# A change to a kernel

A Trainium2 kernel in Tile for eight cores. Each change is traced through the code before it is run; then its result is given, and at the end why.

## The inputs

From the reference program:

~~~python
kernel_name = 'mk_prb_d1_jaxref_r8_5d4ddb'
_drawn_inputs = setup_float32
def setup_float32(seed: int=0):
    np.random.seed(seed)
    _w = jnp.asarray
    def _L0_attn_setup():
        import jax, jax.numpy as jnp
        import numpy as np
        B, S, D = (2, 256, 128)
        H, DH = (16, 64)
        SCALE = DH ** (-0.5)
        key = jax.random.key(0)
        ks = jax.random.split(key, 5)
        def w(k, shape):
            return jax.random.normal(k, shape, dtype=jnp.float32) * 0.02
        return {'x': jax.random.normal(ks[0], (B, S, D), dtype=jnp.float32), 'Wq': w(ks[1], (D, H * DH)), 'Wk': w(ks[2], (D, H * DH)), 'Wv': w(ks[3], (D, H * DH)), 'Wo': w(ks[4], (H * DH, D)), 'bo': jnp.zeros((D,), dtype=jnp.float32)}
    _L0_attn_in = _L0_attn_setup()
    def _L0_ffn_setup():
        import jax, jax.numpy as jnp
        import numpy as np
        B, T, D, E = (4, 128, 128, 8)
        HD = 4 * D
        key = jax.random.key(0)
        k1, k2, k3, k4 = jax.random.split(key, 4)
        std = 0.5 * D ** (-0.5)
        bound = 3.0 ** 0.5 * std
        x = jax.random.normal(k1, (B, T, D), dtype=jnp.float32)
        router_w = jax.random.normal(k2, (E, D), dtype=jnp.float32) * 0.02
        expert_fc = jax.random.uniform(k3, (E, D, HD), dtype=jnp.float32, minval=-bound, maxval=bound)
        expert_proj = jax.random.normal(k4, (E, D, HD), dtype=jnp.float32) * 0.02
        return {'x': x, 'router_w': router_w, 'expert_fc': expert_fc, 'expert_proj': expert_proj}
    _L0_ffn_in = _L0_ffn_setup()
    _d = {'L0_attn_x': _L0_attn_in['x'], 'L0_attn_Wq': _L0_attn_in['Wq'], 'L0_attn_Wk': _L0_attn_in['Wk'], 'L0_attn_Wv': _L0_attn_in['Wv'], 'L0_attn_Wo': _L0_attn_in['Wo'], 'L0_attn_bo': _L0_attn_in['bo'], 'L0_ffn_router_w': _L0_ffn_in['router_w'], 'L0_ffn_expert_fc': _L0_ffn_in['expert_fc'], 'L0_ffn_expert_proj': _L0_ffn_in['expert_proj']}
    _x0 = _d['L0_attn_x']
    _d['L0_attn_x'] = jax.random.normal(jax.random.fold_in(jax.random.key(0), 1), (1, 2048, 128), dtype=_x0.dtype)
    del _x0
    return _d
def setup_float32(seed=0):
    import zlib
    import numpy as np
    out = dict(_drawn_inputs(seed))
    spreads = {'L0_attn_bo': (0.0, 0.316)}
    factors = {'L0_attn_Wq': 8.0, 'L0_attn_Wk': 8.0, 'L0_attn_Wv': 8.0, 'L0_attn_Wo': 8.0}
    for name, (base, spread) in spreads.items():
        noise = np.random.default_rng([zlib.crc32(name.encode()), seed]).standard_normal(out[name].shape)
        drawn = base * np.exp(spread * noise) if base else spread * noise
        out[name] = jnp.asarray(drawn.astype(out[name].dtype))
    for name, factor in factors.items():
        out[name] = (out[name] * factor).astype(out[name].dtype)
    return out
def setup_inputs():
    return {k: jnp.asarray(v).astype(jnp.bfloat16) for k, v in setup_float32(0).items()}
~~~

## The kernel

This version passes the check below.

~~~python
from contextlib import ExitStack
import concourse.bass as bass
from concourse import mybir
from concourse.masks import make_identity
BF = mybir.dt.bfloat16
F32 = mybir.dt.float32
ALU = mybir.AluOpType
ACTF = mybir.ActivationFunctionType
AX = mybir.AxisListType
ENG = mybir.EngineType
CORES = ("core_a", "core_b", "hbm")
GROUP = [list(range(8))]
LIMIT = 64.0
def input_shard_spec():
    return {
        "L0_attn_x": (None, CORES, None),
        "L0_attn_Wq": (None, CORES),
        "L0_attn_Wk": (None, CORES),
        "L0_attn_Wv": (None, CORES),
        "L0_ffn_expert_proj": (CORES, None, None),
    }
def sync_dep(tc, later, earlier, why):
    tc.add_manual_dep(later.ins, earlier.ins.name,
                      mybir.DependencyInfo(mybir.DependencyClass.Sync, mybir.DependencyReason.DATA), reason=why)
def kernel(tc, ins, outs):
    nc = tc.nc
    out = outs[0]
    x, wq, wk, wv = (ins["L0_attn_" + n] for n in ("x", "Wq", "Wk", "Wv"))
    wo, bo = ins["L0_attn_Wo"], ins["L0_attn_bo"]
    rw, fc, proj = (ins["L0_ffn_" + n] for n in ("router_w", "expert_fc", "expert_proj"))
    with tc.sbuf_pool(name="const", bufs=1) as cp, tc.sbuf_pool(name="work", bufs=2) as wp, \
            tc.sbuf_pool(name="pp", bufs=9) as pp, \
            tc.psum_pool(name="ps", bufs=2) as ps, tc.psum_pool(name="pb", bufs=2) as pb, tc.psum_pool(name="pa", bufs=1) as pa, \
            tc.manual_schedule(engines={ENG.PE, ENG.Activation, ENG.DVE, ENG.SP, ENG.Pool}), ExitStack() as stack:
        def C(shape, dt, name):
            return cp.tile(shape, dt, name=name)
        def S():
            return ps.tile([128, 2, 512], F32, name="S", tag="S")
        def B(dt=F32):
            return pb.tile([128, 512 if dt == F32 else 1024], dt, name="B", tag="B")
        exchange = []
        def post(key, last, dst, src, **pattern):
            cc, sems, shared = exchange[-1]
            if key not in shared:
                shared[key] = [next(sems), 0, []]
            entry = shared[key]
            entry[1] += cc.remote_dma_broadcast_einops(dst, src, remote_sem=entry[0], **pattern)
            entry[2].append(dst)
            if last:
                cc.wait_inc(entry[0], entry[1], acquire=entry[2])
        def gather(key, dst, src, last=True):
            post(key, last, dst, src, repeat="R p f -> S p R f")
        def alltoall(key, dst, src, last=True):
            post(key, last, dst, src, rearrange="R p S f -> S p R f")
        xt = [C([128, 128], BF, f"xt{t}") for t in range(2)]
        wk_s, wq_s, wv_s = C([128, 128], BF, "wk_s"), C([128, 128], BF, "wq_s"), C([128, 128], BF, "wv_s")
        nc.sync.dma_start(out=xt[0][:], in_=x[0, 0:128])
        nc.gpsimd.dma_start(out=wk_s[:], in_=wk[:, :])
        nc.sync.dma_start(out=xt[1][:], in_=x[0, 128:256])
        nc.sync.dma_start(out=wq_s[:], in_=wq[:, :])
        nc.sync.dma_start(out=wv_s[:], in_=wv[:, :])
        rw_s = C([8, 128], BF, "rw_s")
        nc.sync.dma_start(out=rw_s[:], in_=rw[:, :])
        pj_s = C([128, 512], BF, "pj_s")
        nc.sync.dma_start(out=pj_s[:], in_=proj[0])
        eps = C([128, 1], F32, "eps")
        nc.vector.memset(eps[:], 1e-5)
        warm = wp.tile([128, 1], F32, name="warm")
        nc.scalar.activation(warm[:], eps[:], ACTF.Sqrt)
        acc = [pa.tile([128, 512], F32, name=f"acc{i}") for i in range(2)]
        zero = C([128, 512], BF, "zero")
        nc.vector.memset(zero[:], 0.0)
        def spin(n, w=512):
            for _ in range(n):
                nc.tensor.matmul(acc[1][:, 0:w], lhsT=zero[:, 0:128], rhs=zero[:, 0:w], start=True, stop=True)
        spin(6)
        ident = C([128, 128], BF, "ident")
        make_identity(nc, ident[:])
        ones = C([128, 128], BF, "ones")
        nc.gpsimd.memset(ones[:], 1.0)
        iota8 = C([128, 8], F32, "iota8")
        nc.gpsimd.iota(iota8[:], pattern=[[1, 8]], base=0, channel_multiplier=0,
                       allow_small_or_imprecise_dtypes=True)
        v1 = C([128, 16, 2, 65], BF, "v1")
        nc.gpsimd.memset(v1[:, :, :, 64:65], 1.0)
        xall = [C([128, 8, 32 * nb], BF, f"xall{g}") for g, nb in enumerate((1, 3, 4))]
        pjt = C([128, 8, 512], BF, "pjt")
        kT = C([128, 2048], BF, "kT")
        qT = C([128, 8, 256], BF, "qT")
        otr = [C([128, 8, 128], BF, f"otr{t}") for t in range(2)]
        yall = [C([128, 8, 128], BF, f"yall{t}") for t in range(2)]
        accf = C([128, 2, 128], F32, "accf")
        og = [C([128, 8, 128], BF, f"og{u}") for u in range(2)]
        rest = C([128, 2, 8, 32], BF, "rest")
        ksq, qsq = C([128, 2048], BF, "ksq"), C([128, 2048], BF, "qsq")
        big = C([128, 4], BF, "big")
        y7 = [C([128, 128], BF, f"y7{u}") for u in range(2)]
        bigs = C([128, 8, 4], BF, "bigs")
        heads = C([128, 2], BF, "heads")
        unsafe = C([1, 1], mybir.dt.int32, "unsafe")
        mask = C([128, 2, 8], F32, "mask")
        xown = C([128, 2, 128], BF, "xown")
        shared = xall + [pjt, otr[0], otr[1], yall[0], yall[1], og[0], og[1], rest, bigs]
        cc = stack.enter_context(tc.collective(replica_groups=GROUP, shared_outs=[t[:] for t in shared], sems=13))
        exchange.append((cc, iter(cc.sems), {}))
        mvs, sds, xtp, evac = [], [], [], []
        raw = ps.tile([128, 2, 1024], BF, name="raw", tag="S")
        for t in range(2):
            nc.tensor.transpose(raw[:, 0, t * 128:(t + 1) * 128], xt[t][:], ident[:])
        for t in range(2):
            st = wp.tile([128, 6], F32, name="st")
            mv = C([128, 2], F32, f"mv{t}")
            nc.vector.bn_stats(out=st[:], in_=xt[t][:])
            nc.vector.bn_aggr(out=mv[:], in_=st[:])
            sd = wp.tile([128, 1], F32, name="sd")
            nc.scalar.activation(sd[:], mv[:, 1:2], ACTF.Sqrt, bias=eps[:])
            sds.append(sd)
            mvs.append(mv)
        for t in range(2):
            rstd = wp.tile([128, 1], F32, name="rstd")
            nc.vector.reciprocal(rstd[:], sds[t][:])
            xn = wp.tile([128, 128], BF, name="xn")
            nc.vector.tensor_scalar(out=xn[:], in0=xt[t][:], scalar1=mvs[t][:, 0:1], scalar2=rstd[:],
                                    op0=ALU.subtract, op1=ALU.mult)
            xtp.append(B(BF))
            nc.tensor.transpose(xtp[t][:, 0:128], xn[:], ident[:])
        evac.append(nc.vector.tensor_copy(xown[:, 0], xtp[0][:, 0:128]))
        nc.tensor.transpose(raw[:, 0, 256:264], rw_s[:], ident[0:8, 0:8])
        evac.append(nc.vector.tensor_copy(xown[:, 1], xtp[1][:, 0:128]))
        nc.scalar.activation(warm[:], eps[:], ACTF.Exp)
        xraw = C([128, 264], BF, "xraw")
        nc.vector.tensor_copy(xraw[:], raw[:, 0, 0:264])
        bo_b = C([128, 128], BF, "bo_b")
        wo_s = C([128, 8, 128], BF, "wo_s")
        fc_s = [C([128, 2, 512], BF, f"fc_s{i}") for i in range(4)]
        late = [nc.sync.dma_start(out=fc_s[i][:], in_=fc[2 * i:2 * i + 2].rearrange("e d h -> d e h")) for i in range(4)]
        late.append(nc.sync.dma_start(out=bo_b[:], in_=bo[:].unsqueeze(0).broadcast_to([128, 128])))
        late.append(nc.sync.dma_start(out=wo_s[:], in_=wo.rearrange("(r p) d -> p r d", p=128)))
        for d in late:
            sync_dep(tc, d, evac[1], "the exchange of the tokens goes first on the DMA engines")
        for c in range(4):
            nc.tensor.matmul(acc[0][:, c * 128:(c + 1) * 128], lhsT=pj_s[:, c * 128:(c + 1) * 128], rhs=ident[:],
                             start=(c == 0), stop=True, skip_group_check=True)
        pjo = C([128, 512], BF, "pjo")
        nc.scalar.copy(pjo[:], acc[0][:])
        gather("x0", xall[0][:], xown[:, 0, 0:32])
        gather("x1", xall[1][:], xown[:, 0, 32:128])
        gather("x2", xall[2][:], xown[:, 1])
        gather("pj", pjt[:], pjo[:])
        nc.gpsimd.memset(heads[:], 0.0)
        nc.gpsimd.memset(heads[0:64, 0:1], 1.0)
        nc.gpsimd.memset(heads[64:128, 1:2], 1.0)
        lgs = C([128, 3, 8], F32, "lgs")
        def routing_mm():
            lg = B()
            for t in range(3):
                nc.tensor.matmul(lg[:, t * 8:t * 8 + 8], lhsT=xraw[:, t * 128:(t + 1) * 128] if t < 2 else ones[:],
                                 rhs=xraw[:, 256:264], start=(t == 0), stop=True, skip_group_check=True)
            nc.vector.tensor_copy(lgs[:].rearrange("p t e -> p (t e)"), lg[:, 0:24])
        mx8 = C([128, 2, 8], F32, "mx8")
        ix8 = C([128, 2, 8], mybir.dt.uint32, "ix8")
        ixf = C([128, 2], F32, "ixf")
        off = C([128, 2, 8], F32, "off")
        def routing_mean():
            for t in range(2):
                nc.gpsimd.tensor_scalar(out=off[:, t], in0=lgs[:, 2], scalar1=mvs[t][:, 0:1], scalar2=None, op0=ALU.mult)
            nc.gpsimd.tensor_tensor(lgs[:, 0:2], lgs[:, 0:2], off[:], op=ALU.subtract)
        def routing():
            for t in range(2):
                nc.vector.max(out=mx8[:, t], in_=lgs[:, t])
                nc.vector.max_index(out=ix8[:, t], in_max=mx8[:, t], in_values=lgs[:, t])
        def masks():
            nc.gpsimd.tensor_copy(ixf[:], ix8[:, :, 0])
            for t in range(2):
                nc.gpsimd.tensor_scalar(out=mask[:, t], in0=iota8[:], scalar1=ixf[:, t:t + 1], scalar2=None,
                                        op0=ALU.is_equal)
        def residual_start():
            for t in range(2):
                nc.gpsimd.tensor_tensor(accf[:, t], xt[t][:], bo_b[:], op=ALU.add)
        def square(dst, src):
            nc.gpsimd.tensor_tensor(dst, src, src, op=ALU.mult)
        def block(b):
            g, i = (0, 0) if b < 1 else (1, b - 1) if b < 4 else (2, b - 4)
            return xall[g][:, :, 32 * i:32 * i + 32]
        def keys(k, nk):
            g, i = (0, k) if k < 2 else (1, k - 2) if k < 8 else (2, k - 8)
            return xall[g][:].rearrange("p r f -> p (r f)")[:, i * 128:(i + nk) * 128]
        def q_mm(dst, j):
            nc.tensor.matmul(dst, lhsT=wq_s[:], rhs=block(j),
                             start=True, stop=True, skip_group_check=True)
        def q_one(j):
            s = B()
            q_mm(s[:, 0:256], j)
            nc.vector.tensor_copy(qT[:, j], s[:, 0:256])
        def q_two(j):
            s = B()
            q_mm(s[:, 0:256], j)
            q_mm(s[:, 256:512], j + 1)
            nc.vector.tensor_copy(qT[:, j:j + 2].rearrange("p j q -> p (j q)"), s[:])
        def k_mm(dst, k0, nk):
            nc.tensor.matmul(dst, lhsT=wk_s[:], rhs=keys(k0, nk), start=True, stop=True, skip_group_check=True)
        def k_copy(src, k0, nk):
            nc.vector.tensor_copy(kT[:, k0 * 128:(k0 + nk) * 128], src)
        def k_four(s, k0):
            k_mm(s[:], k0, 4)
            k_copy(s[:], k0, 4)
        def v_four(s, k0):
            for i in range(4):
                k = k0 + i
                nc.tensor.matmul(s[:, i * 128:(i + 1) * 128], lhsT=keys(k, 1), rhs=wv_s[:],
                                 start=(i == 0), stop=True, skip_group_check=True)
            nc.vector.tensor_copy(v1[:, k0:k0 + 4, :, 0:64], s[:].rearrange("p (k h d) -> p k h d", k=4, h=2))
        sS, pS, accs = {}, {}, {}
        def QK(n):
            j, kk = n // 8, n % 8
            s = sS[n] = S()
            ni, q0, nq = (2, 0, 256) if j < 7 else (4, 128 * (kk // 4), 128)
            for i in range(ni):
                k = (kk * 2 + i) if j < 7 else (kk % 4) * 4 + i
                for h in range(2):
                    hs = slice(64 * h, 64 * h + 64)
                    nc.tensor.matmul(s[:, h, i * nq:(i + 1) * nq], lhsT=kT[hs, k * 128:(k + 1) * 128],
                                     rhs=qT[hs, j, q0:q0 + nq], start=(i == 0), stop=True, skip_group_check=True)
        def EXP(n):
            p = pS[n] = pp.tile([128, 2, 512], BF, name="p")
            nc.scalar.activation(p[:], sS.pop(n)[:], ACTF.Exp, scale=0.125)
        def PV(n):
            j, kk = n // 8, n % 8
            p = pS.pop(n)
            if j == 7:
                for i in range(4):
                    k = (kk % 4) * 4 + i
                    for h in range(2):
                        nc.tensor.matmul(acc[kk // 4][:, h * 65:h * 65 + 65], lhsT=p[:, h, i * 128:(i + 1) * 128],
                                         rhs=v1[:, k, h, :], start=(k == 0 and h == 0), stop=(k == 15),
                                         skip_group_check=True)
                return
            for i in range(2):
                k = kk * 2 + i
                for h in range(2):
                    for u in range(2):
                        c = (h * 2 + u) * 65
                        for rb in range(2):
                            rs = slice(64 * rb, 64 * rb + 64)
                            nc.tensor.matmul(acc[rb][:, c:c + 65],
                                             lhsT=p[rs, h, i * 256 + u * 128:i * 256 + (u + 1) * 128],
                                             rhs=v1[rs, k, h, :],
                                             start=(k == 0 and h == 0 and u == 0), stop=(k == 15),
                                             skip_group_check=True)
        ons = {}
        def normalise(j):
            on = ons[j] = wp.tile([128, 2, 2, 64], BF, name="on")
            rl = wp.tile([128, 4, 1], F32, name="rl")
            half = wp.tile([128, 260], F32, name="half")
            nc.vector.tensor_copy(half[:], acc[0][:, 0:260])
            osum = wp.tile([128, 4, 65], F32, name="osum")
            nc.vector.tensor_tensor(osum[:].rearrange("p a b -> p (a b)"), acc[1][:, 0:260], half[:], op=ALU.add)
            nc.vector.reciprocal(rl[:], osum[:, :, 64:65])
            nc.vector.tensor_tensor(on[:].rearrange("p u h d -> p h u d"),
                                    osum[:, :, 0:64].rearrange("p (h u) d -> p h u d", h=2),
                                    rl[:].rearrange("p (h u) o -> p h u o", h=2).broadcast_to([128, 2, 2, 64]),
                                    op=ALU.mult)
        def normalise_last(u):
            on = wp.tile([128, 2, 64], BF, name="on7")
            ons[u] = on[:]
            rl = wp.tile([128, 2, 1], F32, name="rl7")
            src = acc[u][:, 0:130].rearrange("p (h d) -> p h d", d=65)
            nc.vector.reciprocal(rl[:], src[:, :, 64:65])
            nc.vector.tensor_tensor(on[:], src[:, :, 0:64], rl[:].broadcast_to([128, 2, 64]), op=ALU.mult)
        def send_last(u):
            s = B()
            nc.tensor.matmul(s[:, 0:128], lhsT=ons.pop(u).rearrange("p h d -> p (h d)"), rhs=ident[:], start=True, stop=True)
            ot = wp.tile([128, 128], BF, name="ot7")
            nc.vector.tensor_copy(ot[:], s[:, 0:128])
            gather(f"og{u}", og[u][:], ot[:])
        hl = C([128, 2, 128], BF, "hl")
        def split():
            nc.vector.tensor_copy(hl[:, 0], accf[:, 1])
            nc.vector.tensor_tensor(hl[:, 1], accf[:, 1], hl[:, 0], op=ALU.subtract)
        def residual():
            s = B()
            for i in range(2):
                nc.tensor.matmul(s[:, 32 * i:32 * i + 32], lhsT=hl[:, i], rhs=ident[:, 96:128], start=(i == 0), stop=True,
                                 skip_group_check=True)
            rt = wp.tile([128, 64], BF, name="rt")
            nc.vector.tensor_copy(rt[:], s[:, 0:64])
            for i in range(2):
                gather("rest", rest[:, i], rt[:, 32 * i:32 * i + 32], last=(i == 1))
        ys = {}
        def output_last(u):
            s = ys[u] = B()
            for i in range(2):
                nc.tensor.matmul(s[:, 0:128], lhsT=rest[:, i, 4 * u:4 * u + 4].rearrange("p r f -> p (r f)"), rhs=ident[:],
                                 start=(i == 0), stop=False)
            for r in range(8):
                nc.tensor.matmul(s[:, 0:128], lhsT=og[u][:, r], rhs=wo_s[:, r], start=False, stop=(r == 7))
        def store_last(u):
            y = y7[u]
            nc.vector.tensor_copy(y[:], ys.pop(u)[:, 0:128])
            queue = nc.scalar if u == 0 else nc.sync
            queue.dma_start(out=out[0].rearrange("(r t p) d -> r t p d", t=2, p=128)[4 * u:4 * u + 4, 1, 96:128], in_=y[:])
        def norms(src, c):
            s = B()
            for i in range(16):
                nc.tensor.matmul(s[:, 2 * i:2 * i + 2], lhsT=src[:, i * 128:(i + 1) * 128], rhs=heads[:],
                                 start=(i == 0), stop=True, skip_group_check=True)
            nc.vector.tensor_reduce(out=big[:, c:c + 2], in_=s[:, 0:32].rearrange("p (i h) -> p h i", h=2), axis=AX.X, op=ALU.max)
        top = C([32, 1], BF, "top")
        def norms_max():
            s = B()
            nc.tensor.matmul(s[0:32, 0:128], lhsT=bigs[:].rearrange("p r c -> p (r c)"), rhs=ident[:], start=True, stop=True)
            nc.vector.tensor_reduce(out=top[:], in_=s[0:32, 0:128], axis=AX.X, op=ALU.max)
        def norms_flag():
            s = B()
            nc.tensor.matmul(s[0:1, 0:32], lhsT=top[:], rhs=ident[0:32, 0:32], start=True, stop=True)
            tops = wp.tile([1, 8, 4], F32, name="tops")
            nc.vector.tensor_copy(tops[:].rearrange("p r c -> p (r c)"), s[0:1, 0:32])
            nc.vector.tensor_tensor(tops[:, :, 0:2], tops[:, :, 0:2], tops[:, :, 2:4], op=ALU.mult)
            most = wp.tile([1, 1], F32, name="most")
            nc.vector.tensor_reduce(out=most[:], in_=tops[:, :, 0:2], axis=AX.XY, op=ALU.max)
            nc.vector.tensor_scalar(out=unsafe[:], in0=most[:], scalar1=float((8 * LIMIT) ** 2), scalar2=None, op0=ALU.is_gt)
        onall = C([128, 32, 64], BF, "onall")
        headf = C([128, 2], F32, "headf")
        def guarded():
            nc.vector.tensor_copy(headf[:], heads[:])
            with tc.For_i(0, 2) as h:
                mine = wp.tile([128, 1], F32, name="mine")
                nc.vector.tensor_copy(mine[:], headf[:, bass.ds(h, 1)])
                vh = wp.tile([128, 16, 64], BF, name="vh")
                nc.vector.tensor_copy(vh[:].rearrange("p k d -> p k () d"), v1[:, :, bass.ds(h, 1), 0:64])
                with tc.For_i(0, 16) as i:
                    qc = wp.tile([128, 128], BF, name="qc")
                    nc.vector.tensor_scalar(out=qc[:], in0=qT[:].rearrange("p j q -> p (j q)")[:, bass.ds(i * 128, 128)],
                                            scalar1=mine[:], scalar2=None, op0=ALU.mult)
                    ss = [S(), S()]
                    for c in range(4):
                        nc.tensor.matmul(ss[c // 2][:, c % 2], lhsT=qc[:], rhs=kT[:, c * 512:(c + 1) * 512], start=True, stop=True)
                    mx = wp.tile([128, 2], F32, name="mx")
                    for c in range(2):
                        nc.vector.tensor_reduce(out=mx[:, c:c + 1], in_=ss[c][:].rearrange("p b f -> p (b f)"), axis=AX.X, op=ALU.max)
                    nm = wp.tile([128, 1], F32, name="nm")
                    nc.vector.tensor_tensor(nm[:], mx[:, 0:1], mx[:, 1:2], op=ALU.max)
                    nc.vector.tensor_scalar_mul(nm[:], nm[:], -0.125)
                    pg = wp.tile([128, 2, 1024], BF, name="pg")
                    ls = wp.tile([128, 2], F32, name="ls")
                    for c in range(2):
                        nc.scalar.activation(pg[:, c], ss[c][:].rearrange("p b f -> p (b f)"), ACTF.Exp, bias=nm[:],
                                             scale=0.125, accum_out=ls[:, c:c + 1])
                    rg = wp.tile([128, 1], F32, name="rg")
                    nc.vector.tensor_tensor(rg[:], ls[:, 0:1], ls[:, 1:2], op=ALU.add)
                    nc.vector.reciprocal(rg[:], rg[:])
                    pt = wp.tile([128, 16, 128], BF, name="pt")
                    for c in range(2):
                        tp = B(BF)
                        for k in range(8):
                            nc.tensor.transpose(tp[:, k * 128:(k + 1) * 128], pg[:, c, k * 128:(k + 1) * 128], ident[:])
                        nc.vector.tensor_copy(pt[:, 8 * c:8 * c + 8].rearrange("p c f -> p (c f)"), tp[:])
                    for k in range(16):
                        nc.tensor.matmul(acc[0][:, 0:64], lhsT=pt[:, k], rhs=vh[:, k], start=(k == 0), stop=(k == 15))
                    nc.vector.tensor_scalar(out=onall[:, bass.ds(i * 2 + h, 1)].rearrange("p o d -> p (o d)"), in0=acc[0][:, 0:64],
                                            scalar1=rg[:], scalar2=None, op0=ALU.mult)
        hqs, hrs = {}, {}
        def expert_h(e, b):
            s = B()
            for c in range(2):
                nc.tensor.matmul(s[:, c * 256:(c + 1) * 256],
                                 lhsT=fc_s[e // 2][:, e % 2, (2 * b + c) * 128:(2 * b + c + 1) * 128],
                                 rhs=xown[:].rearrange("p t f -> p (t f)"), start=(c == 0), stop=True, skip_group_check=True)
            hr = pp.tile([128, 512], BF, name="hr", bufs=4)
            nc.vector.tensor_scalar_max(hr[:], s[:], 0.0)
            if b == 0:
                hqs[e] = wp.tile([128, 4, 256], BF, name="hq")
            nc.gpsimd.tensor_tensor(hqs[e][:, 2 * b:2 * b + 2].rearrange("p c f -> p (c f)"), hr[:], hr[:], op=ALU.mult)
        def expert_o(e):
            s = B()
            hq = hqs.pop(e)
            for t in range(2):
                for c in range(4):
                    nc.tensor.matmul(s[:, t * 128:(t + 1) * 128], lhsT=hq[:, c, t * 128:(t + 1) * 128],
                                     rhs=pjt[:, e, c * 128:(c + 1) * 128], start=(t == 0 and c == 0), stop=(c == 3),
                                     skip_group_check=True)
            for t in range(2):
                nc.vector.scalar_tensor_tensor(out=accf[:, t], in0=s[:, t * 128:(t + 1) * 128],
                                               scalar=mask[:, t, e:e + 1], in1=accf[:, t], op0=ALU.mult, op1=ALU.add)
        def send(j):
            on = ons.pop(j)
            ot = wp.tile([128, 8, 32], BF, name="ot")
            s = B()
            for u in range(2):
                nc.tensor.matmul(s[:, u * 128:(u + 1) * 128], lhsT=on[:, u].rearrange("p h d -> p (h d)"),
                                 rhs=ident[:], start=(u == 0), stop=True, skip_group_check=True)
            nc.vector.tensor_copy(ot[:].rearrange("p r f -> p (r f)"), s[:, 0:256])
            alltoall("o" + "0000112"[j], otr[j // 4][:, :, 32 * (j % 4):32 * (j % 4) + 32], ot[:], last=j in (3, 5, 6))
        def output(t, lo, hi, key, last=True):
            s = B()
            for r in range(8):
                nc.tensor.matmul(s[0:hi, 0:128], lhsT=otr[t][:, r, 0:hi], rhs=wo_s[:, r], start=(r == 0), stop=(r == 7))
            y = wp.tile([128, 128], BF, name="y")
            nc.vector.tensor_tensor(y[lo:hi], s[lo:hi, 0:128], accf[lo:hi, t], op=ALU.add)
            gather(key, yall[t][lo:hi], y[lo:hi], last=last)
        def store(t, lo, hi, queue):
            queue.dma_start(out=out[0].rearrange("(r t p) d -> t p r d", t=2, p=128)[t, lo:hi], in_=yall[t][lo:hi])
        s = B()
        s1 = B()
        k_mm(s1[:, 0:256], 0, 2)
        q_mm(s[:, 0:256], 0)
        nc.scalar.copy(qT[:, 0], s[:, 0:256])
        k_copy(s1[:, 0:256], 0, 2)
        k_mm(acc[0][:], 2, 4)
        k_mm(acc[1][:, 0:256], 6, 2)
        QK(0)
        k_copy(acc[0][:, 0:256], 2, 2)
        QK(1)
        k_copy(acc[0][:, 256:512], 4, 2)
        k_copy(acc[1][:, 0:256], 6, 2)
        events = {}
        def at(n, f, *a):
            events.setdefault(n, []).append(lambda: f(*a))
        at(0, lambda: k_four(B(), 8))
        at(1, lambda: k_four(B(), 12))
        at(2, lambda: v_four(acc[0], 0))
        at(2, lambda: v_four(acc[1], 4))
        at(3, lambda: v_four(B(), 8))
        at(3, lambda: v_four(B(), 12))
        at(5, q_one, 1)
        at(7, residual_start)
        at(7, routing_mm)
        at(7, routing_mean)
        at(12, routing)
        at(12, masks)
        for i, n in enumerate((16, 17, 18, 19)):
            at(n, lambda i=i: square(ksq[:, i * 512:(i + 1) * 512], kT[:, i * 512:(i + 1) * 512]))
        for i, n in enumerate((26, 27, 33, 49)):
            at(n, lambda i=i: square(qsq[:, i * 512:(i + 1) * 512], qT[:, 2 * i:2 * i + 2].rearrange("p j q -> p (j q)")))
        for j in range(7):
            at(8 * j + 8, normalise, j)
            at(8 * j + 11, send, j)
        at(6, q_one, 2)
        at(19, q_two, 3)
        for e, n in enumerate((9, 13, 21, 23, 29, 37, 39, 45)):
            at(n, expert_h, e, 0)
            at(n, expert_h, e, 1)
        for e, n in enumerate((15, 17, 25, 31, 33, 41, 47, 49)):
            at(n, expert_o, e)
        at(27, q_two, 5)
        at(43, q_one, 7)
        at(35, norms, ksq, 0)
        at(51, norms, qsq, 2)
        at(51, lambda: gather("big", bigs[:], big[:]))
        at(50, split)
        at(51, residual)
        at(53, output, 0, 0, 128, "y0", False)
        at(55, output, 1, 0, 64, "y0")
        at(55, store, 0, 0, 128, nc.sync)
        at(55, store, 1, 0, 64, nc.sync)
        at(55, norms_max)
        at(57, norms_flag)
        at(63, output, 1, 64, 96, "y1")
        at(63, store, 1, 64, 96, nc.sync)
        at(64, normalise_last, 1)
        at(64, output_last, 0)
        at(64, send_last, 1)
        at(64, store_last, 0)
        at(64, output_last, 1)
        at(64, store_last, 1)
        at(60, normalise_last, 0)
        at(61, send_last, 0)
        pv_at = {0: 4, 1: 5, 2: 5, 3: 6, 4: 6, 5: 7, 6: 8, 7: 8}
        for n in range(9, 56, 2):
            pv_at[n - 1] = n + 1
        for j in range(1, 8):
            pv_at[8 * j] = 8 * j + 2
        for n in range(64 + 1):
            if 0 < n and n + 1 < 64:
                QK(n + 1)
            if n < 64:
                EXP(n)
            for i in range(64):
                if pv_at.get(i, i + 1) == n:
                    PV(i)
            for ev in events.get(n, ()):
                ev()
            if n == 60:
                flag = nc.values_load(unsafe[0:1, 0:1], min_val=0, max_val=1)
        stack.close()
        with tc.If(flag != 0):
            with tc.collective(replica_groups=GROUP, shared_outs=[t[:] for t in otr + yall + og], sems=6) as cc:
                exchange.append((cc, iter(cc.sems), {}))
                guarded()
                for j in range(7):
                    ons[j] = onall[:, 4 * j:4 * j + 4].rearrange("p (u h) d -> p u h d", u=2)
                    send(j)
                for u in range(2):
                    ons[u] = onall[:, 28 + 2 * u:30 + 2 * u]
                    send_last(u)
                output(0, 0, 128, "y0", False)
                output(1, 0, 96, "y0")
                store(0, 0, 128, nc.sync)
                store(1, 0, 96, nc.sync)
                for u in range(2):
                    output_last(u)
                    store_last(u)
~~~

## The check

Each version is built for the chip and then run in the instruction-level simulator with its race detector on. The run must end, and the outputs must be finite and agree with the reference within bounds. A version can fail by a data race, a semaphore race, a deadlock, NaN or inf, wrong values, a read of memory that it has not written, or a refusal by the build. The simulator fills memory that was never written with NaN and refuses most reads of bytes that still belong to an earlier tile. Tile gives a tile its slot at its first write; tiles of one tag take their slots in the order in which the code first writes them, while other ready work may be reordered; a deadlock over slots is found when the kernel is built.

## Change 1, to the kernel above

~~~diff
--- before.py
+++ after.py
@@ -90,18 +90,18 @@
         otr = [C([128, 8, 128], BF, f"otr{t}") for t in range(2)]
         yall = [C([128, 8, 128], BF, f"yall{t}") for t in range(2)]
         accf = C([128, 2, 128], F32, "accf")
-        og = [C([128, 8, 128], BF, f"og{u}") for u in range(2)]
+        og = [C([128, 8, 64 if u else 128], BF, f"og{u}") for u in range(3)]
         rest = C([128, 2, 8, 32], BF, "rest")
         ksq, qsq = C([128, 2048], BF, "ksq"), C([128, 2048], BF, "qsq")
         big = C([128, 4], BF, "big")
-        y7 = [C([128, 128], BF, f"y7{u}") for u in range(2)]
+        y7 = [C([128, 128], BF, f"y7{u}") for u in range(3)]
         bigs = C([128, 8, 4], BF, "bigs")
         heads = C([128, 2], BF, "heads")
         unsafe = C([1, 1], mybir.dt.int32, "unsafe")
         mask = C([128, 2, 8], F32, "mask")
         xown = C([128, 2, 128], BF, "xown")
-        shared = xall + [pjt, otr[0], otr[1], yall[0], yall[1], og[0], og[1], rest, bigs]
-        cc = stack.enter_context(tc.collective(replica_groups=GROUP, shared_outs=[t[:] for t in shared], sems=13))
+        shared = xall + [pjt, otr[0], otr[1], yall[0], yall[1], og[0], og[1], og[2], rest, bigs]
+        cc = stack.enter_context(tc.collective(replica_groups=GROUP, shared_outs=[t[:] for t in shared], sems=14))
         exchange.append((cc, iter(cc.sems), {}))
         mvs, sds, xtp, evac = [], [], [], []
         raw = ps.tile([128, 2, 1024], BF, name="raw", tag="S")
@@ -210,13 +210,14 @@
                 nc.tensor.matmul(s[:, i * 128:(i + 1) * 128], lhsT=keys(k, 1), rhs=wv_s[:],
                                  start=(i == 0), stop=True, skip_group_check=True)
             nc.vector.tensor_copy(v1[:, k0:k0 + 4, :, 0:64], s[:].rearrange("p (k h d) -> p k h d", k=4, h=2))
-        sS, pS, accs = {}, {}, {}
+        LAST = [(0, 128, 4 * i, 4) for i in range(4)] + [(q, 64, k, 8) for q in (128, 192) for k in (0, 8)]
+        sS, pS = {}, {}
         def QK(n):
             j, kk = n // 8, n % 8
             s = sS[n] = S()
-            ni, q0, nq = (2, 0, 256) if j < 7 else (4, 128 * (kk // 4), 128)
+            q0, nq, k0, ni = (0, 256, 2 * kk, 2) if j < 7 else LAST[kk]
             for i in range(ni):
-                k = (kk * 2 + i) if j < 7 else (kk % 4) * 4 + i
+                k = k0 + i
                 for h in range(2):
                     hs = slice(64 * h, 64 * h + 64)
                     nc.tensor.matmul(s[:, h, i * nq:(i + 1) * nq], lhsT=kT[hs, k * 128:(k + 1) * 128],
@@ -228,11 +229,15 @@
             j, kk = n // 8, n % 8
             p = pS.pop(n)
             if j == 7:
-                for i in range(4):
-                    k = (kk % 4) * 4 + i
+                q0, nq, k0, ni = LAST[kk]
+                for i in range(ni):
+                    k = k0 + i
                     for h in range(2):
-                        nc.tensor.matmul(acc[kk // 4][:, h * 65:h * 65 + 65], lhsT=p[:, h, i * 128:(i + 1) * 128],
-                                         rhs=v1[:, k, h, :], start=(k == 0 and h == 0), stop=(k == 15),
+                        if nq == 128:
+                            o, start = acc[0][:, h * 65:h * 65 + 65], k == 0 and h == 0
+                        else:
+                            o, start = acc[q0 == 128][64 * h:64 * h + 64, 0:65], k == 0
+                        nc.tensor.matmul(o, lhsT=p[:, h, i * nq:(i + 1) * nq], rhs=v1[:, k, h, :], start=start, stop=(k == 15),
                                          skip_group_check=True)
                 return
             for i in range(2):
@@ -261,17 +266,35 @@
                                     rl[:].rearrange("p (h u) o -> p h u o", h=2).broadcast_to([128, 2, 2, 64]),
                                     op=ALU.mult)
         def normalise_last(u):
-            on = wp.tile([128, 2, 64], BF, name="on7")
+            if u == 0:
+                on = wp.tile([128, 2, 64], BF, name="on7")
+                rl = wp.tile([128, 2, 1], F32, name="rl7")
+                src = acc[0][:, 0:130].rearrange("p (h d) -> p h d", d=65)
+                nc.vector.reciprocal(rl[:], src[:, :, 64:65])
+                nc.vector.tensor_tensor(on[:], src[:, :, 0:64], rl[:].broadcast_to([128, 2, 64]), op=ALU.mult)
+            else:
+                on = wp.tile([128, 64], BF, name="on8")
+                rl = wp.tile([128, 1], F32, name="rl8")
+                nc.vector.reciprocal(rl[:], acc[u == 1][:, 64:65])
+                nc.vector.tensor_scalar(out=on[:], in0=acc[u == 1][:, 0:64], scalar1=rl[:], scalar2=None, op0=ALU.mult)
             ons[u] = on[:]
-            rl = wp.tile([128, 2, 1], F32, name="rl7")
-            src = acc[u][:, 0:130].rearrange("p (h d) -> p h d", d=65)
-            nc.vector.reciprocal(rl[:], src[:, :, 64:65])
-            nc.vector.tensor_tensor(on[:], src[:, :, 0:64], rl[:].broadcast_to([128, 2, 64]), op=ALU.mult)
-        def send_last(u):
-            s = B()
-            nc.tensor.matmul(s[:, 0:128], lhsT=ons.pop(u).rearrange("p h d -> p (h d)"), rhs=ident[:], start=True, stop=True)
+        def turn(on):
+            s = B()
+            nc.tensor.matmul(s[:, 0:128], lhsT=on.rearrange("p h d -> p (h d)"), rhs=ident[:], start=True, stop=True)
             ot = wp.tile([128, 128], BF, name="ot7")
             nc.vector.tensor_copy(ot[:], s[:, 0:128])
+            return ot
+        def send_last(u):
+            on = ons.pop(u)
+            if u == 0:
+                gather("og0", og[0][:], turn(on)[:])
+                return
+            s = B()
+            for h in range(2):
+                hs = slice(64 * h, 64 * h + 64)
+                nc.tensor.matmul(s[hs, 0:64], lhsT=on[hs], rhs=ident[hs, hs], start=True, stop=True, skip_group_check=True)
+            ot = wp.tile([128, 64], BF, name="ot8")
+            nc.vector.tensor_copy(ot[:], s[:, 0:64])
             gather(f"og{u}", og[u][:], ot[:])
         hl = C([128, 2, 128], BF, "hl")
         def split():
@@ -287,18 +310,22 @@
             for i in range(2):
                 gather("rest", rest[:, i], rt[:, 32 * i:32 * i + 32], last=(i == 1))
         ys = {}
+        PIECES = ((0, 4), (4, 6), (6, 8))
         def output_last(u):
             s = ys[u] = B()
+            lo, hi = PIECES[u]
+            n = 32 * (hi - lo)
             for i in range(2):
-                nc.tensor.matmul(s[:, 0:128], lhsT=rest[:, i, 4 * u:4 * u + 4].rearrange("p r f -> p (r f)"), rhs=ident[:],
+                nc.tensor.matmul(s[0:n, 0:128], lhsT=rest[:, i, lo:hi].rearrange("p r f -> p (r f)"), rhs=ident[:],
                                  start=(i == 0), stop=False)
             for r in range(8):
-                nc.tensor.matmul(s[:, 0:128], lhsT=og[u][:, r], rhs=wo_s[:, r], start=False, stop=(r == 7))
+                nc.tensor.matmul(s[0:n, 0:128], lhsT=og[u][:, r], rhs=wo_s[:, r], start=False, stop=(r == 7))
         def store_last(u):
-            y = y7[u]
-            nc.vector.tensor_copy(y[:], ys.pop(u)[:, 0:128])
+            lo, hi = PIECES[u]
+            y = y7[u][0:32 * (hi - lo)]
+            nc.vector.tensor_copy(y, ys.pop(u)[0:32 * (hi - lo), 0:128])
             queue = nc.scalar if u == 0 else nc.sync
-            queue.dma_start(out=out[0].rearrange("(r t p) d -> r t p d", t=2, p=128)[4 * u:4 * u + 4, 1, 96:128], in_=y[:])
+            queue.dma_start(out=out[0].rearrange("(r t p) d -> r t p d", t=2, p=128)[lo:hi, 1, 96:128], in_=y)
         def norms(src, c):
             s = B()
             for i in range(16):
@@ -447,8 +474,8 @@
         at(35, norms, ksq, 0)
         at(51, norms, qsq, 2)
         at(51, lambda: gather("big", bigs[:], big[:]))
-        at(50, split)
-        at(51, residual)
+        at(54, split)
+        at(57, residual)
         at(53, output, 0, 0, 128, "y0", False)
         at(55, output, 1, 0, 64, "y0")
         at(55, store, 0, 0, 128, nc.sync)
@@ -457,14 +484,18 @@
         at(57, norms_flag)
         at(63, output, 1, 64, 96, "y1")
         at(63, store, 1, 64, 96, nc.sync)
-        at(64, normalise_last, 1)
+        at(60, normalise_last, 0)
+        at(61, send_last, 0)
+        at(62, normalise_last, 1)
+        at(63, send_last, 1)
+        at(64, normalise_last, 2)
         at(64, output_last, 0)
-        at(64, send_last, 1)
+        at(64, send_last, 2)
         at(64, store_last, 0)
         at(64, output_last, 1)
         at(64, store_last, 1)
-        at(60, normalise_last, 0)
-        at(61, send_last, 0)
+        at(64, output_last, 2)
+        at(64, store_last, 2)
         pv_at = {0: 4, 1: 5, 2: 5, 3: 6, 4: 6, 5: 7, 6: 8, 7: 8}
         for n in range(9, 56, 2):
             pv_at[n - 1] = n + 1
@@ -484,19 +515,23 @@
                 flag = nc.values_load(unsafe[0:1, 0:1], min_val=0, max_val=1)
         stack.close()
         with tc.If(flag != 0):
-            with tc.collective(replica_groups=GROUP, shared_outs=[t[:] for t in otr + yall + og], sems=6) as cc:
+            with tc.collective(replica_groups=GROUP, shared_outs=[t[:] for t in otr + yall + og], sems=7) as cc:
                 exchange.append((cc, iter(cc.sems), {}))
                 guarded()
                 for j in range(7):
                     ons[j] = onall[:, 4 * j:4 * j + 4].rearrange("p (u h) d -> p u h d", u=2)
                     send(j)
                 for u in range(2):
-                    ons[u] = onall[:, 28 + 2 * u:30 + 2 * u]
-                    send_last(u)
+                    ot = turn(onall[:, 28 + 2 * u:30 + 2 * u])
+                    if u == 0:
+                        gather("og0", og[0][:], ot[:])
+                    else:
+                        for i in range(2):
+                            gather(f"og{i + 1}", og[i + 1][:], ot[:, 64 * i:64 * i + 64])
                 output(0, 0, 128, "y0", False)
                 output(1, 0, 96, "y0")
                 store(0, 0, 128, nc.sync)
                 store(1, 0, 96, nc.sync)
-                for u in range(2):
+                for u in range(3):
                     output_last(u)
                     store_last(u)
~~~

### Trace

1. Hunks in order.
   - `og` becomes three tiles, widths 128, 64, 64. `y7` becomes three. `shared` gains `og[2]`, and `sems` goes 13 to 14.
   - `LAST` replaces the index arithmetic in `QK` for j = 7. `PV` for j = 7 gets a 64-query form that writes `acc` halves by partition.
   - `normalise_last` and `send_last` get a second form (tags `on8`, `rl8`, `ot8`), and `turn` is factored out.
   - `PIECES` drives `output_last` and `store_last`.
   - `split` moves 50 to 54 and `residual` 51 to 57. The tail events are rearranged.
   - The guarded branch has seven semaphores, splits `ot` into two gathers and loops over three pieces.

2. Semaphore count. First collective keys: x0, x1, x2, pj, o0, o1, o2, big, rest, y0, y1, og0, og1, og2. That is 14, equal to `sems=14`. Guarded keys: o0, o1, o2, og0, og1, og2, y0, equal to `sems=7`. Each key calls `post` with `last` once, so `next(sems)` never runs out and each wait has its own semaphore.

3. `LAST` by hand. Indices 0..3 are (0,128,0,4), (0,128,4,4), (0,128,8,4), (0,128,12,4). Indices 4 and 5 are (128,64,0,8) and (128,64,8,8); 6 and 7 are (192,64,0,8) and (192,64,8,8). `QK(60)`: q0=128, k=0..7, output columns i·64 to i·64+64, with i=7 ending at 512. The bank per h is filled exactly, so `EXP` reads all 1024 written values. `QK(63)`: k=8..15, queries 192..255. Each h has its own bank with `start=(i == 0)`, and the later writes find clear bits on fresh columns and overwrite. The two row tiles (partitions 0 and 64) stay in different banks.

4. `PV(60)`: `o = acc[True][64h:64h+64, 0:65]`, which is `acc[1]`; `lhsT` is [128,64] and `rhs` is [128,65]. Does the start for h=1 at k=0 wipe the h=0 sum? The Trainium skill's PSUM page says a first matmul clears bits only for the bank and the 32-partition quadrants it writes. h=0 covers quadrants 0 and 1, h=1 covers 2 and 3, so the groups are independent. At k=1, start is false and both add. `PV(61)` ends at k=15. The contraction is over 128 rows here, so no row tiling arises.

5. Reuse of `acc`. `pv_at` gives 56→58, 57→58, 58→59, 59→60, 60→61, 61→62, 62→63, 63→64. `normalise_last(0)` at 60 follows `PV(59)` and reads `acc[0]`. `PV(62)` at 63 opens `acc[0]` again with start; it is written later in the code, so Tile makes it wait for the two Vector reads. `normalise_last(1)` at 62 reads `acc[1]` after `PV(61)`. `normalise_last(2)` reads `acc[False]`, `acc[0]`, after `PV(63)`. `normalise(6)` at 56 read `acc[1]` before `PV(60)` at 61. No stale bank is read.

6. `normalise_last(1)`: `rl` is [128,1] from column 64, which all 128 partitions had written. `tensor_scalar` takes one PSUM tensor and one SBUF pointer scalar, which is legal on VectorE. Row 64h+q holds head h, query q.

7. `send_last(1)`: `on[hs]` [64,64] times `ident[hs, hs]` gives d by query at partitions 64h+d, the order `wo_s` uses. `ident[64:128, 64:128]` is an identity block. `s[:, 0:64]` is completely written before `ot8` copies it.

8. Suspicion in the same place: do two row tiles write one bank? Yes: `s[0:64]` comes from rows 0..63 and `s[64:128]` from rows 64..127, back to back, both in one tile of tag B. No dependency beyond queue order separates them. The Trainium skill's PSUM page quotes the vendor that different row tiles may not access one bank at the same time, while its measurement of the error is for one bank and one 32-partition quadrant. These outputs lie in disjoint quadrants, and the same page's rule asks for guarding by bank and quadrant. Under that measured rule the pair is clean; under the vendor's wording by bank alone it is a conflict. This stays a real risk, not closed by any line.

9. Query ownership. `block(7)` orders queries as r·32+f, so 0..127 are r 0..3, 128..191 are r 4..5 and 192..255 are r 6..7. `PIECES` is (0,4), (4,6), (6,8), which matches. `output_last(1)`: `rest[:, i, 4:6]` gives M=64, `og[1][:, r]` is [128,64], and the output is `s[0:64, 0:128]`. The start on i=0 and all later matmuls cover the same 64 rows. `store_last(1)` copies 64 rows into `y7[1][0:64]` and stores [2,32,128]; sizes agree and nothing unwritten is read.

10. Gather shapes: source [128,64], destination [128,8,64] for u = 1, 2; pattern `R p f -> S p R f` fits. For u=0, `turn(on)[:]` is [128,128] into [128,8,128].

11. Tag B, two slots. At 63: `output` takes one and its `y` op frees it; `send_last(1)` takes the other. At 64: `output_last(0)` takes slot a, `send_last(2)` slot b, the `ot8` copy frees b, `output_last(1)` takes b, `store_last(0)` frees a, and `output_last(2)` takes a. On PE, `output_last(0)` waits for og0 and rest, which every core posts at 61 and 57, before this point. `output_last(1)` needs og1, posted at 63. `output_last(2)` needs og2, whose matmul comes earlier on PE. No cycle forms.

12. `split` at 54: the last `expert_o` is at 49, and `output` only reads `accf`, so the value is unchanged. At 57 the code order is `residual`, then `norms_flag`; each frees its B tile through a Vector read. `rest` is still posted before its reader at 64.

13. Names: `ons[2]` held j=2 and was popped at 27; `ons[0]` and `ons[1]` were popped as well. `accs` has no other use. `og` keeps its total bytes, and the rest adds about a kibibyte or less, so no sum is needed.

14. Guarded branch: `onall[:, 28:30]` is query tile 14, heads 0 and 1, and `30:32` is tile 15. `turn` yields (h d) by 128 queries. Columns 0..63 go to `og[1]` and 64..127 to `og[2]`, agreeing with `PIECES`. `y7` rewrites are tracked tiles. How the second collective orders remote writes into `og` is in code not printed.

15. Weighing. Indices, counts, slots and accumulation groups all agree. The riskiest new access is `s[hs, 0:64]` with row tiles 0 and 64 in one bank; the slice `hs` on the output keeps them in separate quadrants, which the measured rule allows. A bank-only checker would report a conflict first, as B. The forecast is a pass with that reserve.

Verdict before the run: it passes the check (chance of passing: 70 in 100).

### Result

The version passed the check.

## Why change 1 passed

A near version read memory that it had not written, or went out of bounds:

~~~text
concourse.bass_interp.WorkerFailure: Worker process crashed during simulation: 1 (exit code 1), 2 (exit code 1), 3 (exit code 1), 5 (exit code 1), 6 (exit code 1), 7 (exit code 1), 8 (exit code 1)
Worker 1 raised RuntimeError: Attempt to read data for sbuf tensor og0_164 (id: 31) accessed memory that's uninitialized
(The other workers' errors are in this exception's `raised`, and on stderr.)
~~~

From that version to this one:

~~~diff
--- before.py
+++ after.py
@@ -311,5 +311,4 @@
                 gather("rest", rest[:, i], rt[:, 32 * i:32 * i + 32], last=(i == 1))
         ys = {}
-        ys = {}
         PIECES = ((0, 4), (4, 6), (6, 8))
         def output_last(u):
@@ -486,4 +485,6 @@
         at(63, output, 1, 64, 96, "y1")
         at(63, store, 1, 64, 96, nc.sync)
+        at(60, normalise_last, 0)
+        at(61, send_last, 0)
         at(62, normalise_last, 1)
         at(63, send_last, 1)
~~~

The change regroups the tail into three pieces, and each `og[u]` needs three things before `output_last(u)`: a normalised `ons[u]`, a `send_last(u)` whose `gather` pushes into `og[u]`, and a wait for the full count. The passing code has all three for u = 0: `at(60, normalise_last, 0)`, `at(61, send_last, 0)`, and `cc.wait_inc(entry[0], entry[1], acquire=entry[2])`. That call holds no engine; it makes this core's later accesses of the acquired buffer wait for the count.

The near version differs only in those two event lines and a doubled `ys = {}`. Without them nothing gathers into `og[0]` in the unguarded path, while `at(64, output_last, 0)` still runs `lhsT=og[u][:, r]`. The message names it: "sbuf tensor og0_164 ... accessed memory that's uninitialized". The message does not print the reading instruction, but in the unguarded path the code reads `og[0]` only in the eight matmuls of `output_last(0)`.

The place at 60 also matters: `PV(62)` at 63 starts `acc[0]` again with a new group, so the first half must be read out earlier. The deciding rule, that a buffer must be written before it is read, comes from the check and the message.

The trace in hindsight. The forecast was right. Step 11 decided it: "output_last(0) waits for og0 and rest, which every core posts at 61 and 57" is the chain that the near version lacks. Step 5 also holds: `PV(62)` reopens `acc[0]` at 63, after `normalise_last(0)` at 60. No step that the pass turns on is false. Step 15 ranked the bank shared by two row tiles as the riskiest; the run shows that the checker accepted these two writes to disjoint quadrants of one bank, and settles nothing for the chip. There steps 8 and 15 claim too much in calling the pair clean by the measured rule: the skill's PSUM page measured different quadrants of one bank as clean between two different engines, and its measurement of two row tiles is for one bank and one quadrant, so the vendor's wording by bank still stands against this pair. In step 14 the guarded arm was not shown to run.

To carry over. When a change splits a tail buffer into pieces and moves its events about, check for each piece that a scheduled normalise and send reach its gather before the scheduled reader, and that the accumulator is read out before its next group starts.
